# A change to a kernel

A Trainium2 kernel in raw Bass. Each change is traced through the code before it is run; then its result is given, and at the end why.

## The inputs

From the reference program:

~~~python
kernel_name = 'mk_decoder_preln_d1_seqx_r8_20c5a9'
~~~

The reference program's inputs, by name, type and shape:

~~~text
x: float32 [8, 128, 128]
ctx_1024: float32 [8, 128, 128]
L0_attn_Wq: float32 [128, 128]
L0_attn_Wk: float32 [128, 128]
L0_attn_Wv: float32 [128, 128]
L0_attn_Wo: float32 [128, 128]
L0_attn_log_c: float32 []
L0_attn_log_beta: float32 []
L0_xattn_igate_kernel: float32 [384, 4]
L0_xattn_igate_bias: float32 [4]
L0_xattn_fgate_kernel: float32 [384, 4]
L0_xattn_fgate_bias: float32 [4]
L0_xattn_outnorm_scale: float32 [128]
L0_ffn_router_w: float32 [8, 128]
L0_ffn_gate_w: float32 [8, 128, 256]
L0_ffn_gate_b: float32 [8, 256]
L0_ffn_up_w: float32 [8, 128, 256]
L0_ffn_up_b: float32 [8, 256]
L0_ffn_down_w: float32 [8, 256, 128]
L0_ffn_down_b: float32 [8, 128]
~~~

## The kernel

This version passes the check below. Parts that the changes do not touch are left out, as marked.

~~~python
import numpy as np
import concourse.bass as bass
from concourse import mybir
from contextlib import ExitStack
B, S, D = 8, 128, 128
NT = B * S
H, DH = 16, 8
XH, XD = 4, 32
E, F, FC = 8, 256, 2
CB = 4
NCH = B // CB
CT = CB * S
PB = 2
NP = B // PB
PT_ = PB * S
FRONT_AT = 13
HALF = S // 2
NU = 2 * B
UW = 768
SLOTS = 8
LN_EPS, ATT_EPS, HEAD_EPS = 1e-5, 1e-8, 1e-6
FAR = 1e30
C_ID = 0
C_BLK = 128
C_CM = 256
C_NSEL = 320
C_COL = C_NSEL + XH
(K_ONE, K_C, K_G1, K_G2, K_M3, K_M36, K_EPS, K_SEPS, K_R8, K_HALF, K_1, K_HEPS, K_EPSB) = range(13)
C_IOTA = C_COL + 16
C_TOT = C_IOTA + CB * E
B_ID = 0
B_SEL = 128
B_SEL2 = B_SEL + 8
B_MASK = B_SEL2 + 2 * S
B_SLOT = B_MASK + S
B_TOT = B_SLOT + 4
LN_SHIFT = float(np.exp(2 * (0.693 - 0.25)))
def constants():
# ... lines 39 to 60 left out
    c[:, C_IOTA:] = np.tile(np.arange(E), CB)[None, :]
# ... lines 62 to 73 left out
def head_rows():
    p = np.arange(128)
    return (8 * (p // 32 % 2) + 2 * (p % 4) + p // 64) * DH + p // 4 % DH
def stack_rows():
    r = np.zeros((128, 4, PT_), np.float32)
    row = np.arange(128)
    r[(row // DH % SLOTS == 6) & (row % DH >= 3) & (row % DH < 6)] = 1.0
    return r.astype(mybir.dt.np(mybir.dt.bfloat16))
def decoder_layer(nc, x, ctx, ctx_t, wq_t, wk_t, wv_t, wo_t, log_c, log_beta, ig_k, ig_b, fg_k, fg_b,
# ... lines 83 to 86 left out
    ALU, ACT, AX = mybir.AluOpType, mybir.ActivationFunctionType, mybir.AxisListType
    es = ExitStack()
    with es:
        def sb(name, shape, dt=fp32):
            return es.enter_context(nc.sbuf_tensor(name, shape, dt))
        def over(old, shape, dt=fp32, at=0):
            n = int(np.prod(shape[1:]))
            axes = " ".join("abcd"[:len(shape) - 1])
            flat = old[0:shape[0], at:at + n]
            flat = flat if dt == fp32 else flat.bitcast(dt)
            return flat.rearrange(f"p ({axes}) -> p {axes}", **dict(zip("abcd", shape[1:])))
        def sem(name):
            return es.enter_context(nc.semaphore(name))
        q_dram = nc.dram_tensor("q_split", [NP, 4, SLOTS, DH, 4, PT_], bf16, kind="Internal").ap()
        k_dram = nc.dram_tensor("k_split", [NP, SLOTS, 2, 2, DH, 4, PT_], bf16, kind="Internal").ap()
        n_dram = nc.dram_tensor("n_split", [NP, 2, 2, DH, 4, PT_], bf16, kind="Internal").ap()
        cf = sb("cf", [128, C_TOT])
        cb = sb("cb", [128, B_TOT], bf16)
        ident = cf[:, C_ID:C_ID + 128]
# ... lines 106 to 118 left out
        acc = ctx_sb
        ctx1 = sb("ctx1", [128, B, XH, XD + 1])
        wg_raw = sb("wg_raw", [128, 3, 36])
        wg = sb("wg", [128, 2, 36])
# ... lines 123 to 131 left out
        xn = sb("xn", [128, CB, D])
        xT = sb("xT", [128, NT])
        proj_mem = sb("proj_mem", [128, 8 * CT])
        qkf = over(proj_mem, [128, 2, CT])
        qk_sq = over(proj_mem, [128, 2, CT], at=2 * CT)
        wn = over(proj_mem, [128, 2, CT], at=4 * CT)
        r1 = over(proj_mem, [128, 2, CT], at=6 * CT)
        w1_mem = sb("w1_mem", [128, 2 * CT])
        w1 = over(w1_mem, [128, 2, CT])
        wd = over(proj_mem, [128, E * FC, D])
        u0 = sb("u0", [128, 2, CT], bf16)
        u1 = sb("u1", [128, 2, CT], bf16)
        split_mem = sb("split_mem", [128, NCH * SLOTS * CT])
        split = [split_mem[:, n * SLOTS * CT:(n + 1) * SLOTS * CT].bitcast(bf16)
                 .rearrange("p (s n t) -> p s n t", s=2, n=SLOTS) for n in range(NCH)]
        ctxT = over(split_mem, [128, NT], at=2048)
        ksl = sb("ksl", [128, CT], bf16)
        nsl = sb("nsl", [128, NCH, CT], bf16)
        vab = sb("vab", [128, B, 2, 144])
        sk_, sn_ = ([sb(f"{n}{k}", [128, 4, PT_], bf16) for k in range(2)] for n in ("stk", "stn"))
        sq_ = [sb(f"stq{k}", [128, 8 * PB, 2, HALF], bf16) for k in range(2)]
        v_st = [sb(f"v_st{k}", [128, PB, 144]) for k in range(2)]
        dist_mem = sb("dist_mem", [128, 10 * UW])
        e2 = over(dist_mem, [128, 2, UW])
        l1 = over(dist_mem, [128, 2, UW], at=2 * UW)
        sqn = sb("sqn", [128, UW])
        wt = over(dist_mem, [128, 2, UW], at=4 * UW)
        da = over(dist_mem, [128, 2, UW], at=6 * UW)
        prod = over(dist_mem, [128, 2, UW], at=8 * UW)
        lp = sb("lp", [128, UW])
        m_ge = sb("m_ge", [128, 2, UW], u8)
        m_gt = sb("m_gt", [128, 2, UW], u8)
        dist = sb("dist", [128, 4, UW])
        nm = sb("nm", [128, 8])
        nmr = sb("nmr", [128, 2, 8])
        nmp = sb("nmp", [128, 3, 8], bf16)
        shift = sb("shift", [128, 128], bf16)
        pT = sb("pT", [128, 2, UW])
        o_sb = sb("o_sb", [128, H, DH + 1])
        o_rec = sb("o_rec", [128, H])
        o_n = sb("o_n", [128, H, DH])
        oT = sb("oT", [128, 128])
        xblk = [over(split_mem, [128, CB, XH, S]), over(dist_mem, [128, CB, XH, S], at=4 * NT)]
        frow = over(split_mem, [36, 2, CT], at=3072)
        lf = over(proj_mem, [4, CT], at=4 * CT)
        cs = over(proj_mem, [4, CT], at=5 * CT)
        runmax_all = [over(w1_mem, [128, CT], at=c * CT) for c in range(NCH)]
        runmax = [t[0:4, :] for t in runmax_all]
        arow = over(proj_mem, [36, CT], at=7 * CT)
        aT = sb("aT", [128, NCH, CB, 36])
        enm = sb("enm", [128, NCH, CB, XH])
        dT = over(split_mem, [128, 2, XH, S], at=4096)
        cT = over(split_mem, [128, 2, XH, S], at=5120)
        hs = over(dist_mem, [128, CB, XH, XD + 1], at=6 * NT)
        hden = sb("hden", [128, 3, CB * XH])
        hn = over(split_mem, [128, CB * XH, XD], at=6144)
        hc = over(split_mem, [128, CB * XH, XD], at=6656)
        hq = over(split_mem, [128, CB * XH, XD], at=7168)
        hst = sb("hst", [128, 8, CB * XH])
        lg = sb("lg", [128, CB, E])
        top = sb("top", [128, CB, 8])
        topi = sb("topi", [128, CB, 8], u32)
        rt = sb("rt", [128, 5, CB, E])
        rsum = sb("rsum", [128, 4, CB])
        wts = sb("wts", [128, B, E])
        wtsT = sb("wtsT", [E, CT])
        x3T = over(dist_mem, [128, NT])
        xhi = sb("xhi", [128, NT], fp32r)
        xlo = sb("xlo", [128, NT], fp32r)
        whi = sb("whi", [128, 2, 2, F], fp32r)
        wlo = sb("wlo", [128, 2, 2, F], fp32r)
        sil = over(dist_mem, [128, 2, CT], at=3 * NT)
        hT = over(dist_mem, [128, 4, CT], at=4 * NT)
        P1 = es.enter_context(nc.psum_tensor("P1", [128, 2, 512], fp32))
        P2 = es.enter_context(nc.psum_tensor("P2", [128, 2, 512], fp32))
        P3 = es.enter_context(nc.psum_tensor("P3", [128, 2, 512], fp32))
        PO = es.enter_context(nc.psum_tensor("PO", [128, 512], fp32))
        PM = es.enter_context(nc.psum_tensor("PM", [128, 512], fp32))
        names = ("cf_in par_in cb_in wqkv_in misc_in ctx_in exp_in stack0 v0_in v1_in out_done "
                 "bn_done mv_done lnv_done r0_done nt_done xn_done tr_full xT_done "
                 "v_full nrm_full qkf_done sq_done v_done wn_done split_b split_c split_done low_done "
                 "par_a coef_done init_done chain_a chain_d chain_p "
                 "d2_full n1_full e2_done l1_done sqn_done wt_done lp_done ds_done pT_done shift_done oT_done "
                 "ge_done da_done sel_done prod_done dist_done nm_done o_copied o_done x1_done "
                 "gt_done causal_done nmT_full t_full pv_done oT_full wo_full "
                 "g_full abs_done l1p_done a_done rT_full aT_done enm_done ex_full dT_done cT_done "
                 "hs_done hq_done hr_done "
                 "lg_full lg_done re_done rexp_done wts_done wT_full wT_done bias_full acc_done xhl_done "
                 "w_ready whi_done gu_full sil_done h_done y_full y_done qk_full par_ln o_rec_done nm0_done nm1_done nm2_done nm3_done "
                 "qk2_full hh_full hc_done hvar_done xhi_done wg_done xblk0 passed blk_done zeroed").split()
        sm = {n: sem(n) for n in names}
# ... lines 223 to 226 left out
        class At:
            def __init__(self, i, k):
                self.i, self.k = i, k
            def __add__(self, d):
                return At(self.i, self.k + d)
            def __sub__(self, d):
                return At(self.i, self.k - d)
            def there(self):
                return self.i is not None or 0 <= self.k < NU
            def n(self, more=0):
                v = self.k + more
                if self.i is None:
                    return v if v > 0 else None
                assert v > 0, "a wait on a register stays above zero"
                return self.i * 4 + v
            def batch(self, more=0):
                v = 2 * (self.k // 4) + (self.k % 2) + more
                if self.i is None:
                    return v
                assert v > 0, "a wait on a register stays above zero"
                return self.i * 2 + v
            def ends_batch(self):
                return self.k % 4 >= 2 and self.there()
        def wait(eng, name, n):
            if n is None or (isinstance(n, int) and n <= 0):
                return
            eng.wait_ge(sm[name], n)
        def pass_waits(eng):
            eng.sem_inc(sm["passed"], 1)
        def steps(eng, step, first, last, lo, hi, front):
            for s in range(first, lo):
                step(At(None, s))
            with eng.Fori(0, (hi - lo + 1) // 4) as i:
                for j in range(4):
                    step(At(i, lo + j))
            for s in range(hi + 1, NU + 5):
                if s <= last:
                    step(At(None, s))
                if 0 <= s - FRONT_AT < 5:
                    front(0, s - FRONT_AT)
# ... lines 267 to 296 left out
        def linker(eng, name):
            count = [0]
            def link(ins):
                count[0] += 1
                ins.then_inc(sm[name], 1)
                eng.wait_ge(sm[name], count[0])
            return link
        NO = {(k, c): 2 * k + c for k in range(3) for c in range(NCH)}
        def chunk(t, c):
            return t[:, c * CB:(c + 1) * CB, :]
        def tok(t, c, b=None):
            return t[:, c * CT:(c + 1) * CT] if b is None else t[:, c * CT + b * S:c * CT + (b + 1) * S]
        def wide(t, *shape):
            return t.broadcast_to(list(shape))
        def load_stack(sp, bp, k):
            n = bass.ds(bp, 1)
            for j in range(2):
                r = slice(j * HALF, (j + 1) * HALF)
                q = q_dram[n, 2 * j + k].rearrange("a s d g (m t) -> (a s d) (g m) t", t=HALF)
                sp.dma_start(sq_[k][r, :, j, :], q).then_inc(stack_in[k], 16)
                sp.dma_start(sk_[k][r, :, :], k_dram[n, :, j, k].rearrange("a s d g t -> (a s) d (g t)")).then_inc(stack_in[k], 16)
                last = slice(j * HALF + HALF - DH, (j + 1) * HALF)
                sp.dma_start(sn_[k][last, :, :], n_dram[n, j, k].rearrange("a d g t -> (a d) (g t)")).then_inc(stack_in[k], 16)
        def load_values(sp, bp, k):
            sp.dma_start(v_st[k][:, :, :], vab[:, bass.ds(bp * PB, PB), k, :]).then_inc(sm[f"v{k}_in"], 16)
        def cross_bank(m):
            return (PO, PM)[m % 2] if m < CB else P1[:, m % 2, :]
        def back_banks(c):
            return (PM[:, :], PO[:, :]) if c == 0 else (P3[:, 0, :], P3[:, 1, :])
        @block.sync
        def _(sp):
# ... lines 328 to 380 left out
            def next_stack(bp, k):
                sp.wait_ge(sm["d2_full"], bp * 4 + (2 * k - 2))
                sp.wait_ge(sm["n1_full"], bp * 4 + (2 * k - 2))
                load_stack(sp, bp, k)
            def next_values(bp, k):
                sp.wait_ge(sm["pv_done"], bp * 4 + (2 * k - 2))
                load_values(sp, bp, k)
            for k in range(2):
# ... lines 389 to 401 left out
        def _(pool):
# ... lines 403 to 444 left out
            def zeros(s):
                if s == 5:
                    for n in range(NP):
                        pool.wait_ge(stored[n], 96)
                    pool.memset(arow[:, :], 0.0)
                    pool.memset(w1_mem[:, :], 0.0)
                    pool.memset(xblk[0][:, :, :, :], 0.0).then_inc(sm["xblk0"], 1)
# ... lines 452 to 460 left out
            pool.wait_ge(sm["ctx_in"], 32)
            pool.tensor_copy(ctx1[:, :, :, 0:XD], ctx_sb[:, :, :].rearrange("p b (h d) -> p b h d", h=XH)).then_inc(sm["par_a"], 1)
            pool.wait_ge(sm["exp_in"], 48)
            def prepare(z, e, slot):
                w = wgu[:, bass.ds(e, 1), :, :].rearrange("p a g f -> p (a g f)")
                hi = whi[:, slot].rearrange("p g f -> p (g f)")
                lo = wlo[:, slot].rearrange("p g f -> p (g f)")
                if not isinstance(z, int) or z >= 2:
                    pool.wait_ge(sm["gu_full"], z * 2 - 2)
                pool.tensor_copy(hi, w).then_inc(sm["whi_done"], 1)
                pool.wait_ge(sm["whi_done"], z + 1)
                pass_waits(pool)
                pool.tensor_tensor(lo, w, hi, ALU.subtract).then_inc(sm["w_ready"], 1)
# ... lines 474 to 482 left out
        def _(act):
            link = linker(act, "chain_a")
            A = act.activation
            act.preload_act_table_set("natural_log_exp_and_others")
            def parameters():
                act.wait_ge(sm["cf_in"], 16)
                act.wait_ge(sm["par_in"], 32)
                link(A(par_w[:, 0, :], par[:, :], ACT.Abs))
                link(A(par_w[:, 1, :], par_w[:, 0, :], ACT.Exp, scale=-1.0))
                A(par_w[:, 2, :], par_w[:, 1, :], ACT.Ln, bias=col(K_1)).then_inc(sm["par_ln"], 1)
            def rstd_start(n, var, eps, done, before, store):
                act.wait_ge(sm[before], n)
                link(A(store[0], var, ACT.Ln, bias=eps))
                A(store[1], store[0], ACT.Exp, scale=-0.5).then_inc(sm[done], 1)
            def norm_rstd(n):
                wait(act, "xn_done", CB * (n - 1))
                rstd_start(CB * (n + 1), mv[:, n % 2, :, 1], eps_col[:, :], "r0_done", "mv_done",
                           (rs[:, n % 2, 0, :], rs[:, n % 2, 1, :]))
            def evacuate_xT(n, src, dst):
                act.wait_ge(sm["tr_full"], n + 1)
                A(dst, src, ACT.Copy).then_inc(sm["xT_done"], 1)
            act.wait_ge(sm["init_done"], 1)
            norm_rstd(NO[0, 0])
            parameters()
            evacuate_xT(NO[0, 0], PM[:, :], tok(xT, 0))
            norm_rstd(NO[0, 1])
            for c in range(NCH):
                wait(act, "split_b", 2 * c)
                wait(act, "nrm_full", 2 * c)
                for s in range(2):
                    act.wait_ge(sm["qk_full"], 2 * c + s + 1)
                    sign = 1.0 if s == 0 else -2.0
                    A(split[c][:, s, 0:3, :] if s == 0 else split[c][:, s, 1:6:2, :],
                      P1[:, s, :].unsqueeze(1).broadcast_to([128, 3, CT]), ACT.Copy, scale=sign)
                    A(qkf[:, s, :], P1[:, s, :], ACT.Copy, scale=sign).then_inc(sm["qkf_done"], 1)
                    A(qk_sq[:, s, :], P1[:, s, :], ACT.Square).then_inc(sm["sq_done"], 1)
                if c == 0:
                    evacuate_xT(NO[0, 1], PM[:, :], tok(xT, 1))
                act.wait_ge(sm["v_full"], c + 1)
                act.wait_ge(sm["init_done"], 2)
                for k in range(2):
                    va = vab[:, c * CB:(c + 1) * CB, k, 0:72].rearrange("p b (h n) -> p b h n", n=DH + 1)
                    A(va[:, :, :, 0:DH], P3[:, 0, :].rearrange("p (b k h n) -> p b k h n", b=CB, k=2, h=8)[:, :, k, :, :],
                      ACT.Copy)
                    for i in range(2):
                        vb = vab[:, c * CB:(c + 1) * CB, k, 72 + 36 * i:108 + 36 * i].rearrange(
                            "p b (j q n) -> p b j q n", j=2, q=2)
                        lo = P3[0:HALF, 0, :].rearrange("p (b m q j n) -> p b m q j n", b=CB, m=4, q=2, j=2)
                        hi = P3[HALF:128, 1, 0:256].rearrange("p (b m j n) -> p b m j n", b=CB, m=4, j=2)
                        A(vb[0:HALF, :, :, 0, 0:DH], lo[:, :, 2 * k + i, 0, :, :], ACT.Copy)
                        last = A(vb[HALF:128, :, :, 1, 0:DH], hi[:, :, 2 * k + i, :, :], ACT.Copy)
                last.then_inc(sm["v_done"], 1)
                act.wait_ge(sm["coef_done"], 1)
                wait(act, "split_done", c)
                for s in range(2):
                    act.wait_ge(sm["nrm_full"], 2 * c + s + 1)
                    bias = {} if s == 0 else {"bias": col(K_C)}
                    A(u0[:, s, :], P2[:, s, :], ACT.Identity, scale=coef[:, :], **bias)
                    A(wn[:, s, :], P2[:, s, :], ACT.Identity, scale=coef[:, :], **bias).then_inc(sm["wn_done"], 1)
            def step(s):
                u, t = s + 1, s - 3
                p = u.k % 2
                ps1, ps2 = (P[:, :, 0:384] for P in (P1, P2))
                def row(t, w=None):
                    r = t[:, :] if w is None else t[:, w, :]
                    return r.rearrange("p (i n) -> p i n", i=2)
                if u.there():
                    wait(act, "d2_full", u.n(1))
                    for w in ("l1_done", "ge_done", "prod_done", "gt_done"):
                        wait(act, w, u.n(-1))
                    A(row(e2, p), ps1, ACT.Relu).then_inc(sm["e2_done"], 1)
                x = s - 5
                if x.ends_batch():
                    act.wait_ge(sm["oT_full"], x.batch(1))
                    A(oT[:, :], PM[:, 0:128], ACT.Copy).then_inc(sm["oT_done"], 1)
                if u.there():
                    wait(act, "e2_done", u.n(1))
                    wait(act, "da_done", u.n(-1))
                    A(l1[:, p, :], e2[:, p, :], ACT.Ln, scale=LN_SHIFT, bias=col(K_SEPS)).then_inc(sm["l1_done"], 1)
                if t.there():
                    wait(act, "t_full", t.n(1))
                    wait(act, "pv_done", t.n(-1))
                    A(row(pT, t.k % 2), P3[:, :, 0:384], ACT.Exp, scale=nbeta[:, :]).then_inc(sm["pT_done"], 1)
                if u.there():
                    wait(act, "n1_full", u.n(1))
                    wait(act, "wt_done", u.n())
                    A(row(sqn), ps2, ACT.Square, scale=col(K_R8), bias=col(K_R8)).then_inc(sm["sqn_done"], 1)
                if s.there():
                    wait(act, "prod_done", s.n(1))
                    wait(act, "ds_done", s.n())
                    A(lp[:, :], prod[:, s.k % 2, :], ACT.Ln, scale=16.0).then_inc(sm["lp_done"], 1)
                if u.there():
                    wait(act, "sqn_done", u.n(1))
                    wait(act, "prod_done", u.n(-1))
                    A(wt[:, p, :], sqn[:, :], ACT.Square, bias=col(K_HALF)).then_inc(sm["wt_done"], 1)
                t = s - 2
                if t.there():
                    wait(act, "nmT_full", t.n(1))
                    wait(act, "t_full", t.n())
                    A(shift[0:24, :], PM[0:24, 0:64].bitcast(bf16), ACT.Copy).then_inc(sm["shift_done"], 1)
                if s.there():
                    wait(act, "lp_done", s.n(1))
                    wait(act, "t_full", s.n(-3))
                    A(dist[:, s.k % 4, :], lp[:, :], ACT.Exp, scale=0.5).then_inc(sm["ds_done"], 1)
            def front(c, k):
                n = NO[1, c]
                if k == 0:
                    norm_rstd(n)
                if k == 2:
                    act.wait_ge(sm["xblk0"], c + 1)
                    act.wait_ge(sm["tr_full"], n + 1)
                    A(tok(xT, c), P1[:, 0, :], ACT.Copy).then_inc(sm["xT_done"], 1)
                    for h in range(XH):
                        r = slice(h * XD, (h + 1) * XD)
                        last = A(xblk[c][r, :, h, :], P1[r, 0, :].rearrange("p (b s) -> p b s", b=CB), ACT.Copy)
                    last.then_inc(sm["blk_done"], 1)
                if k == 3:
                    act.wait_ge(sm["g_full"], c + 1)
                    fr = slice(32, 36)
                    wait(act, "a_done", c)
                    A(frow[fr, 0, :], P1[fr, 1, :], ACT.Abs, bias=gb[fr, :]).then_inc(sm["abs_done"], 1)
                    act.wait_ge(sm["abs_done"], c + 1)
                    link(A(frow[fr, 0, :], frow[fr, 0, :], ACT.Exp, scale=-1.0))
                    A(frow[fr, 0, :], frow[fr, 0, :], ACT.Ln, bias=col(K_1, fr)).then_inc(sm["l1p_done"], 1)
                if k == 4:
                    act.wait_ge(sm["rT_full"], c + 1)
                    A(aT[:, c, :, :], P1[:, 0, 0:144].rearrange("p (b n) -> p b n", b=CB), ACT.Copy).then_inc(sm["aT_done"], 1)
                    act.wait_ge(sm["aT_done"], c + 1)
                    A(enm[:, c, :, :], aT[:, c, :, 32:36], ACT.Exp, scale=-1.0).then_inc(sm["enm_done"], 1)
            def row(m):
                if m < B:
                    act.wait_ge(sm["ex_full"], m + 1)
                    wait(act, "cT_done", m - 1)
                    for h in range(XH):
                        last = A(dT[:, m % 2, h, :], P3[:, m % 2, h * S:(h + 1) * S], ACT.Exp,
                                 bias=aT[:, m // CB, m % CB, h:h + 1])
                    last.then_inc(sm["dT_done"], 1)
            def back(c, k):
# ... lines 621 to 624 left out
                if k == 1:
                    rstd_start(c + 1, hst[:, 2, :], col(K_HEPS), "hr_done", "hvar_done", (hst[:, 3, :], hst[:, 4, :]))
                if k == 2:
                    norm_rstd(n)
                if k == 4:
                    evacuate_xT(n, back_banks(c)[0], tok(x3T, c))
                    act.wait_ge(sm["xT_done"], n + 1)
                    A(tok(xhi, c), tok(x3T, c), ACT.Copy).then_inc(sm["xhi_done"], 1)
                if k == 5:
                    act.wait_ge(sm["re_done"], c + 1)
                    A(rt[:, 2, :, :], rt[:, 1, :, :], ACT.Exp).then_inc(sm["rexp_done"], 1)
                if k == 6:
                    act.wait_ge(sm["wT_full"], c + 1)
                    wait(act, "bias_full", c)
                    A(wtsT[:, :], back_banks(c)[0][0:E, :], ACT.Copy).then_inc(sm["wT_done"], 1)
            def silu(z, e):
                for f in range(FC):
                    n = z * 2 + (f + 1)
                    act.wait_ge(sm["gu_full"], n)
                    wait(act, "h_done", n - 2)
                    P = (P1, P2)[f]
                    pass_waits(act)
                    A(sil[:, f, :], P[:, 0, :], ACT.Silu,
                      bias=gub[:, 0, bass.ds(e * FC + f, 1)]).then_inc(sm["sil_done"], 1)
# ... lines 649 to 653 left out
        def _(dve):
            link = linker(dve, "chain_d")
            V = dve
            V.memset(sq_[0][:, :, :, :], 0.0)
            V.memset(sq_[1][:, :, :, :], 0.0).then_inc(sm["zeroed"], 1)
            def parameters():
                dve.wait_ge(sm["par_in"], 32)
                dve.wait_ge(sm["cf_in"], 16)
                link(V.tensor_scalar(par_w[:, 3, :], par[:, :], 0.0, None, ALU.max))
                dve.wait_ge(sm["par_ln"], 1)
                link(V.tensor_tensor(par_w[:, 3, :], par_w[:, 3, :], par_w[:, 2, :], ALU.add))
                V.tensor_scalar(nbeta[:, :], par_w[:, 3, 1:2], 0.5, -0.25, ALU.add, ALU.mult)
                V.scalar_tensor_tensor(coef[:, :], par_w[:, 3, 0:1], col(K_C), col(K_ONE), ALU.mult,
                                       ALU.add).then_inc(sm["coef_done"], 1)
            def refine(var, eps, r0, t, r):
                link(V.tensor_tensor(t, r0, r0, ALU.mult))
                link(V.scalar_tensor_tensor(t, var, eps, t, ALU.add, ALU.mult))
                link(V.tensor_scalar(t, t, -0.5, 1.5, ALU.mult, ALU.add))
                link(V.tensor_tensor(r, r0, t, ALU.mult))
            def norm_stats(n, src, c):
                p = n % 2
                for b in range(CB):
                    last = V.bn_stats(bst[:, p, b, :], src[:, c * CB + b, :])
                link(last)
                for b in range(CB):
                    V.bn_aggr(mv[:, p, b, :], bst[:, p, b, :]).then_inc(sm["mv_done"], 1)
            def norm_rows(n, src, c):
                p = n % 2
                dve.wait_ge(sm["r0_done"], n + 1)
                refine(mv[:, p, :, 1], LN_EPS, rs[:, p, 1, :], rs[:, p, 2, :], rs[:, p, 4, :])
                wait(dve, "tr_full", n)
                for b in range(CB):
                    V.tensor_scalar(xn[:, b, :], src[:, c * CB + b, :], mv[:, p, b, 0:1], rs[:, p, 4, b:b + 1],
                                    ALU.subtract, ALU.mult).then_inc(sm["xn_done"], 1)
            for c in range(NCH):
                dve.wait_ge(x_in[c], 16)
# ... lines 690 to 692 left out
                    parameters()
            for c in range(NCH):
                for s in range(2):
                    sp_ = split[c][:, s]
                    first = sp_[:, s, :]
                    mid = sp_[:, 3:5, :] if s == 0 else sp_[:, 2:5:2, :]
                    dve.wait_ge(sm["qkf_done"], 2 * c + s + 1)
                    wait(dve, "low_done", 2 * c)
                    V.tensor_tensor(r1[:, s, :], qkf[:, s, :], first, ALU.subtract).then_inc(sm["split_b"], 1)
                    dve.wait_ge(sm["split_b"], 2 * c + s + 1)
                    V.tensor_copy(mid, r1[:, s, :].unsqueeze(1).broadcast_to([128, 2, CT])).then_inc(sm["split_c"], 1)
                for s in range(2):
                    dve.wait_ge(sm["wn_done"], 2 * c + s + 1)
                    link(V.scalar_tensor_tensor(w1[:, s, :], u0[:, s, :], col(K_G1), wn[:, s, :], ALU.mult, ALU.add))
                    link(V.tensor_copy(u1[:, s, :], w1[:, s, :]))
                    dst = split[c][:, 0, 6, :] if s == 0 else ksl[:, :]
                    link(V.scalar_tensor_tensor(dst, u1[:, s, :], col(K_G2), w1[:, s, :], ALU.mult, ALU.add))
                V.tensor_scalar(split[c][:, 1, 7, :], ksl[:, :], col(K_M3), None, ALU.mult)
                V.tensor_scalar(nsl[:, c, :], ksl[:, :], col(K_M36), None, ALU.mult).then_inc(sm["split_done"], 1)
            def step(s):
                def row(t, w):
                    return t[:, w, :].rearrange("p (i n) -> p i n", i=2)
                n1 = P2[:, :, 0:384]
                low, far, near = s - 2, s - 1, s + 1
                if s.there():
                    p = s.k % 2
                    wait(dve, "l1_done", s.n(1))
                    wait(dve, "sqn_done", s.n(1))
                    wait(dve, "dist_done", s.n(-1))
                    V.scalar_tensor_tensor(row(da, p), row(l1, p), 2.0, n1, ALU.mult, ALU.add).then_inc(sm["da_done"], 1)
                    wait(dve, "ge_done", s.n(1))
                    wait(dve, "wt_done", s.n(1))
                    pass_waits(dve)
                    V.copy_predicated(row(wt, p), row(m_ge, p), n1).then_inc(sm["sel_done"], 1)
                if s.there():
                    wait(dve, "sel_done", s.n(1))
                    wait(dve, "lp_done", s.n(-1))
                    V.scalar_tensor_tensor(prod[:, p, :], e2[:, p, :], ATT_EPS, wt[:, p, :], ALU.add,
                                           ALU.mult).then_inc(sm["prod_done"], 1)
                if low.there():
                    wait(dve, "causal_done", low.n(1))
                    d = row(dist, low.k % 4)
                    m = nm[:, :].rearrange("p (i q) -> p i q", i=2)
                    V.tensor_reduce(m[:, :, 0:2], d[:, :, 0:256].rearrange("p i (j n) -> p i j n", j=2), AX.X, ALU.min,
                                    negate=True)
                    V.tensor_reduce(m[:, :, 2:4], d[:, :, 256:384].rearrange("p i (j n) -> p i j n", j=2), AX.X, ALU.min,
                                    negate=True).then_inc(sm["nm0_done"], 1)
                if low.there():
                    wait(dve, "nm0_done", low.n(1))
                    wait(dve, "nmT_full", low.n())
                    V.tensor_copy(nmp[:, 0, :], nm[:, :]).then_inc(sm["nm1_done"], 1)
                t = s - 5
                if t.ends_batch():
                    dve.wait_ge(sm["wo_full"], t.batch(1))
                    b = bass.ds(t.batch(1) - 1, 1)
                    V.tensor_tensor(x1[:, b, :].rearrange("p a d -> p (a d)"), PM[:, 0:128],
                                    x_sb[:, b, :].rearrange("p a d -> p (a d)"), ALU.add).then_inc(sm["x1_done"], 1)
                if near.there():
                    wait(dve, "e2_done", near.n(1))
                    wait(dve, "sel_done", near.n(-1))
                    V.tensor_scalar(m_ge[:, near.k % 2, :], e2[:, near.k % 2, :], ATT_EPS, 0.01, ALU.add,
                                    ALU.is_ge).then_inc(sm["ge_done"], 1)
                if low.there():
                    wait(dve, "nm1_done", low.n(1))
                    V.tensor_tensor(nmr[:, 0, :], nm[:, :], nmp[:, 0, :], ALU.subtract).then_inc(sm["nm2_done"], 1)
                if low.there():
                    wait(dve, "nm2_done", low.n(1))
                    V.tensor_copy(nmp[:, 1, :], nmr[:, 0, :]).then_inc(sm["nm3_done"], 1)
                    wait(dve, "nm3_done", low.n(1))
                    V.tensor_tensor(nmp[:, 2, :], nmr[:, 0, :], nmp[:, 1, :], ALU.subtract).then_inc(sm["nm_done"], 1)
                if far.there():
                    wait(dve, "ds_done", far.n(1))
                    wait(dve, "gt_done", far.n(1))
                    wait(dve, "da_done", far.n(1))
                    pass_waits(dve)
                    V.copy_predicated(dist[:, far.k % 4, :], m_gt[:, far.k % 2, :], da[:, far.k % 2, :]).then_inc(sm["dist_done"], 1)
                t = s - 4
                if t.ends_batch():
                    wait(dve, "pv_done", t.n(1))
                    bl = t.k % 2
                    o = PO[:, bl * 144:(bl + 1) * 144].rearrange("p (h n) -> p h n", n=DH + 1)
                    V.tensor_copy(o_sb[:, :, :], o).then_inc(sm["o_copied"], 1)
                    dve.wait_ge(sm["o_copied"], t.batch(1))
                    V.reciprocal(o_rec[:, :], o_sb[:, :, DH]).then_inc(sm["o_rec_done"], 1)
                    dve.wait_ge(sm["o_rec_done"], t.batch(1))
                    V.tensor_tensor(o_n[:, :, :], o_sb[:, :, 0:DH],
                                    o_rec[:, :].unsqueeze(2).broadcast_to([128, H, DH]), ALU.mult).then_inc(sm["o_done"], 1)
            def front(c, k):
                n = NO[1, c]
                if k == 0:
                    if c == 0:
                        dve.wait_ge(sm["misc_in"], 160)
                        link(V.tensor_copy(wg[:, 0, :], wg_raw[:, 0, :]))
                        V.tensor_tensor(wg[:, 1, :], wg_raw[:, 1, :], wg_raw[:, 2, :], ALU.add).then_inc(sm["wg_done"], 1)
                    dve.wait_ge(sm["x1_done"], CB * (c + 1))
                    norm_stats(n, x1, c)
                if k == 1:
                    norm_rows(n, x1, c)
                if k == 3:
                    fr = slice(32, 36)
                    dve.wait_ge(sm["abs_done"], c + 1)
                    link(V.tensor_scalar(frow[fr, 1, :], P1[fr, 1, :], gb[fr, :], 0.0, ALU.add, ALU.min))
                    dve.wait_ge(sm["l1p_done"], c + 1)
                    link(V.tensor_tensor(lf[:, :], frow[fr, 1, :], frow[fr, 0, :], ALU.subtract))
                    for b in range(CB):
                        cols = slice(b * S, (b + 1) * S)
                        last = V.tensor_tensor_scan(cs[:, cols], col(K_1, slice(0, 4)).to_broadcast([4, S]), lf[:, cols], 0.0, ALU.mult, ALU.add)
                    link(last)
                    wait(dve, "rT_full", c)
                    dve.wait_ge(sm["xblk0"], 1)
                    link(V.scalar_tensor_tensor(arow[0:4, :], P1[0:4, 1, :], gb[0:4, :], cs[:, :], ALU.add, ALU.subtract))
                    for b in range(CB):
                        cols = slice(b * S, (b + 1) * S)
                        last = V.tensor_tensor_scan(runmax[c][:, cols], arow[0:4, cols], arow[0:4, cols], -3e38, ALU.max, ALU.max)
                    link(last)
                    V.tensor_tensor(arow[32:36, :], cs[:, :], runmax[c][:, :], ALU.add).then_inc(sm["a_done"], 1)
            def row(m):
                if m < B:
                    dve.wait_ge(sm["qk2_full"], m + 1)
                    dve.wait_ge(sm["dT_done"], m + 1)
                    wait(dve, "hh_full", m - 1)
                    V.scalar_tensor_tensor(cT[:, m % 2].rearrange("p h s -> p (h s)"), P2[:, m % 2, :], XD ** -0.5,
                                           dT[:, m % 2].rearrange("p h s -> p (h s)"), ALU.mult,
                                           ALU.mult).then_inc(sm["cT_done"], 1)
                if m > 0:
                    dve.wait_ge(sm["hh_full"], m)
                    V.tensor_copy(hs[:, (m - 1) % CB, :, :],
                                  cross_bank(m - 1)[:, 0:132].rearrange("p (h n) -> p h n", h=XH)).then_inc(sm["hs_done"], 1)
            def back(c, k):
                n = NO[2, c]
                full = [128, CB * XH, XD]
                if k == 0:
                    dve.wait_ge(sm["hs_done"], CB * (c + 1))
                    dve.wait_ge(sm["enm_done"], c + 1)
                    hall = hs[:, :, :, :].rearrange("p b h n -> p (b h) n")
                    enm_ = enm[:, c, :, :].rearrange("p b h -> p (b h)")
                    link(V.scalar_tensor_tensor(hden[:, 0, :], hall[:, :, XD], -1.0, enm_, ALU.mult, ALU.max))
                    link(V.tensor_tensor(hden[:, 0, :], hden[:, 0, :], hall[:, :, XD], ALU.max))
                    link(V.tensor_scalar(hden[:, 1, :], hden[:, 0, :], 1e-6, None, ALU.add))
                    link(V.reciprocal(hden[:, 2, :], hden[:, 1, :]))
                    link(V.tensor_tensor(hn[:, :, :], hall[:, :, 0:XD], hden[:, 2, :].unsqueeze(2).broadcast_to(full), ALU.mult))
                    link(V.tensor_reduce(hst[:, 0, :], hn[:, :, :], AX.X, ALU.add))
                    link(V.tensor_scalar(hst[:, 1, :], hst[:, 0, :], 1.0 / XD, None, ALU.mult))
                    V.tensor_tensor(hc[:, :, :], hn[:, :, :], hst[:, 1, :].unsqueeze(2).broadcast_to(full), ALU.subtract).then_inc(sm["hc_done"], 1)
                if k == 1:
                    dve.wait_ge(sm["hq_done"], c + 1)
                    link(V.tensor_reduce(hst[:, 5, :], hq[:, :, :], AX.X, ALU.add))
                    V.tensor_scalar(hst[:, 2, :], hst[:, 5, :], 1.0 / XD, None, ALU.mult).then_inc(sm["hvar_done"], 1)
                if k == 2:
                    dve.wait_ge(sm["hr_done"], c + 1)
# ... lines 843 to 853 left out
                if k == 5:
# ... lines 855 to 875 left out
                    link(V.reciprocal(rsum[:, 3, :], rsum[:, 2, :]))
                    V.tensor_tensor(chunk(wts, c), rt[:, 4, :, :], rsum[:, 3, :].unsqueeze(2).broadcast_to(all_), ALU.mult).then_inc(sm["wts_done"], 1)
                if k == 7:
                    dve.wait_ge(sm["bias_full"], c + 1)
                    V.tensor_tensor(chunk(acc, c), chunk(x2, c), back_banks(c)[1].rearrange("p (b d) -> p b d", b=CB),
                                    ALU.add).then_inc(sm["acc_done"], 1)
            def hidden(z, e, slot):
                for f in range(FC):
                    dve.wait_ge(sm["sil_done"], z * 2 + (f + 1))
                    if not isinstance(z, int) or z >= 2:
                        dve.wait_ge(sm["y_full"], z - 1)
                    V.scalar_tensor_tensor(hT[:, 2 * slot + f, :], (P1, P2)[f][:, 1, :],
                                           gub[:, 1, bass.ds(e * FC + f, 1)], sil[:, f, :], ALU.add,
                                           ALU.mult).then_inc(sm["h_done"], 1)
            def weigh(z, e, c, slot):
                dve.wait_ge(sm["y_full"], z + 1)
                if not isinstance(z, int) or z >= 1:
                    dve.wait_ge(sm["y_done"], z)
                P = (PO, PM)[slot]
                for b in range(CB):
                    t = c * CB + b
                    last = V.scalar_tensor_tensor(acc[:, t, :], P[:, b * D:(b + 1) * D], wts[:, t, bass.ds(e, 1)],
                                                  acc[:, t, :], ALU.mult, ALU.add)
                last.then_inc(sm["y_done"], 1)
# ... lines 900 to 911 left out
        def _(pe):
            def mm(out_, lhsT, rhs, start=True, stop=True, **more):
                return nc.tensor.matmul(out_, lhsT, rhs, start=start, stop=stop, **more)
            def transpose_rows(n, P):
                pe.wait_ge(sm["xn_done"], CB * (n + 1))
                for b in range(CB):
                    last = mm(P[:, b * S:(b + 1) * S], xn[:, b, :], ident, is_transpose=True)
                last.then_inc(sm["tr_full"], 1)
# ... lines 920 to 922 left out
            for c in range(NCH):
# ... lines 924 to 926 left out
                for s, w in enumerate((wq_sb, wk_sb)):
                    wait(pe, "sq_done", 2 * c)
                    mm(P1[:, s, :], w[:, :], tok(xT, c)).then_inc(sm["qk_full"], 1)
                if c == 0:
                    transpose_rows(NO[0, 1], PM)
# ... lines 932 to 938 left out
                for s in range(2):
                    pe.wait_ge(sm["sq_done"], 2 * c + s + 1)
                    mm(P2[:, s, :], headblk, qk_sq[:, s, :]).then_inc(sm["nrm_full"], 1)
            def scores(u, P, right, done):
                k, bl = u.k % 4 // 2, u.k % 2
                keys = bl * S
                for g in range(4):
                    i, j = g // 2, g % 2
                    q = [sq_[k][:, (g * PB + bl) * 2 + m].rearrange("p h t -> p (h t)") for m in range(2)]
                    mm(P[:, i, j * S:(j + 1) * S], q[1], right[k][:, g, keys:keys + S])
                    last = mm(P[:, i, 2 * S + j * HALF:2 * S + (j + 1) * HALF], q[0], right[k][:, g, keys:keys + HALF])
                last.then_inc(sm[done], 1)
            def pair_count(u, each):
                m = (u.k // 4 + 1) * each
                return m if u.i is None else u.i * each + m
            def step(s):
# ... lines 955 to 970 left out
                if t.ends_batch():
                    pe.wait_ge(sm["oT_done"], t.batch(1))
                    mm(PM[:, 0:128], oT[:, :], wo_sb[:, :]).then_inc(sm["wo_full"], 1)
                t = s - 3
                if t.there():
                    wait(pe, "pT_done", t.n(1))
                    k, bl = t.k % 4 // 2, t.k % 2
                    pe.wait_ge(sm[f"v{k}_in"], pair_count(t, 16))
                    v = t.k % 4
                    if v == 0:
                        o = t.batch()
                    elif v == 3:
                        o = t.batch()
                    else:
                        o = None
                    if o is not None:
                        wait(pe, "o_copied", o)
                    out_ = PO[:, bl * 144:(bl + 1) * 144]
                    for i in range(2):
                        for j in range(2):
                            for h in range(2):
                                head = 2 * (4 * k + 2 * i + j) + h
                                hl = 2 * (2 * i + j) + h
                                w = pT[:, t.k % 2, i * 384 + j * S + h * HALF:i * 384 + j * S + (h + 1) * HALF]
                                mm(out_[HALF:128, head * 9:head * 9 + 9], w, v_st[k][:, bl, hl * 9:hl * 9 + 9])
                        for h in range(2):
                            w = pT[:, t.k % 2, i * 384 + 2 * S + h * HALF:i * 384 + 2 * S + (h + 1) * HALF]
# ... lines 998 to 1000 left out
                            if dst is None:
                                dst = out_[0:HALF, (first - 1) * 9:(first - 1) * 9 + 36].rearrange(
                                    "p (q n) -> p q n", n=18)[:, :, 9:18]
                            at = 72 + 36 * i + 18 * h
                            last = mm(dst, w, v_st[k][:, bl, at:at + 18].rearrange("p (q n) -> p q n", q=2))
                    last.then_inc(sm["pv_done"], 1)
                t = s - 2
                if t.there():
                    wait(pe, "nm_done", t.n(1))
                    wait(pe, "shift_done", t.n())
                    x_ = s - 5
                    if x_.ends_batch():
                        wait(pe, "x1_done", x_.batch(1))
                    mm(PM[0:24, 0:64].bitcast(bf16), nmp[:, :, :].rearrange("p a b -> p (a b)"), ident_b,
                       is_transpose=True).then_inc(sm["nmT_full"], 1)
                t = s - 2
                if t.there():
                    wait(pe, "shift_done", t.n(1))
                    wait(pe, "pT_done", t.n())
                    for i in range(2):
                        for q in range(3):
                            cols = slice(q * S, (q + 1) * S)
                            mm(P3[:, i, cols], dist[:, t.k % 4, i * 384 + q * S:i * 384 + (q + 1) * S], ident,
                               stop=False, is_transpose=True)
                            at = B_SEL + 4 * i + q
                            pick = cb[:, at:at + 1].to_broadcast([128, S]) if q < 2 \
                                else cb[:, B_SEL2 + i * S:B_SEL2 + (i + 1) * S]
                            last = mm(P3[:, i, cols], pick, shift[:, :], start=False)
                    last.then_inc(sm["t_full"], 1)
                t = s - 4
                if t.ends_batch():
                    pe.wait_ge(sm["o_done"], t.batch(1))
                    u2 = s - 2
                    if u2.there():
                        wait(pe, "shift_done", u2.n(1))
                    xd = s - 5
                    if t.k % 4 == 3:
                        pe.wait_ge(sm["x1_done"], t.batch())
                    mm(PM[:, 0:128], o_n[:, :, :].rearrange("p h n -> p (h n)"), ident, is_transpose=True).then_inc(sm["oT_full"], 1)
            pe.wait_ge(sm["init_done"], 2)
            pe.wait_ge(sm["cb_in"], 16)
            pe.wait_ge(sm["misc_in"], 160)
            def front(c, k):
                if k == 1:
                    wait(pe, "e2_done", NU)
                    wait(pe, "aT_done", c)
                    transpose_rows(NO[1, c], P1[:, 0, :])
                if k == 2:
                    pe.wait_ge(sm["ctx_in"], 32)
                    pe.wait_ge(sm["wg_done"], 1)
                    pe.wait_ge(sm["xT_done"], NO[1, c] + 1)
                    wait(pe, "a_done", c)
                    mm(P1[0:36, 1, :], wg[:, 0, :], tok(xT, c), stop=False)
                    mm(P1[0:36, 1, :], wg[:, 1, :], tok(ctxT, c), start=False).then_inc(sm["g_full"], 1)
                if k == 4:
                    pe.wait_ge(sm["blk_done"], c + 1)
                    pe.wait_ge(sm["a_done"], c + 1)
                    for b in range(CB):
                        last = mm(P1[:, 0, b * 36:(b + 1) * 36], arow[:, b * S:(b + 1) * S], ident[0:36, 0:36], is_transpose=True)
                    last.then_inc(sm["rT_full"], 1)
            def row(m):
                c, b = m // CB, m % CB
                if m < B:
                    if m == 0:
                        pe.wait_ge(sm["pT_done"], NU)
                        pe.wait_ge(sm["sel_done"], NU)
                        pe.wait_ge(sm["par_a"], 1)
                        pe.wait_ge(sm["o_copied"], B)
                        pe.wait_ge(sm["x1_done"], B)
                    wait(pe, "dT_done", m - 1)
                    for h in range(XH):
                        mm(P3[:, m % 2, h * S:(h + 1) * S], ident_b, cb[:, B_MASK:B_MASK + S], stop=False)
                        pick = cf[:, C_NSEL + h:C_NSEL + h + 1].to_broadcast([128, S])
                        last = mm(P3[:, m % 2, h * S:(h + 1) * S], pick, runmax_all[c][:, b * S:(b + 1) * S],
                                  start=False)
                    last.then_inc(sm["ex_full"], 1)
                    wait(pe, "cT_done", m - 1)
                    mm(P2[:, m % 2, :], tok(ctxT, c, b), xblk[c][:, b].rearrange("p h s -> p (h s)")).then_inc(sm["qk2_full"], 1)
                if m > 0:
                    k = m - 1
                    if k == CB:
                        pe.wait_ge(sm["aT_done"], NCH)
                    pe.wait_ge(sm["cT_done"], k + 1)
                    wait(pe, "hs_done", k - 1)
                    for h in range(XH):
                        last = mm(cross_bank(k)[:, h * 33:(h + 1) * 33], cT[:, k % 2, h, :], ctx1[:, k, h, :])
                    last.then_inc(sm["hh_full"], 1)
            def back(c, k):
                T, U = back_banks(c)
# ... lines 1090 to 1092 left out
                if k == 4:
                    pe.wait_ge(sm["xT_done"], NO[2, c] + 1)
                    for b in range(CB):
                        last = mm(U[:, b * E:(b + 1) * E], tok(x3T, c, b), rw[:, :])
                    last.then_inc(sm["lg_full"], 1)
                if k == 6:
                    pe.wait_ge(sm["wts_done"], c + 1)
                    for b in range(CB):
                        last = mm(T[0:E, b * S:(b + 1) * S], wts[:, c * CB + b, :], ident, is_transpose=True)
                    last.then_inc(sm["wT_full"], 1)
                if k == 7:
# ... lines 1104 to 1108 left out
            def gate_up(z, c, slot):
# ... lines 1110 to 1115 left out
                for f in range(FC):
                    wait(pe, "h_done", z * 2 + (f - 1))
                    P = (P1, P2)[f]
# ... lines 1119 to 1124 left out
            def down(z, e, slot):
# ... lines 1126 to 1130 left out
                P = (PO, PM)[slot]
# ... lines 1132 to 1148 left out
def kernel(**inputs):
# ... lines 1150 to 1171 left out
    args = [nc.dram_tensor(n, v.shape, mybir.dt.from_np(v.dtype), kind="ExternalInput").ap() for n, v in arrays.items()]
    out = nc.dram_tensor("out", (B, S, D), mybir.dt.float32, kind="ExternalOutput").ap()
# ... lines 1174 to 1177 left out
~~~

## The check

Each version is built for the chip and then run in the instruction-level simulator with its race detector on. The run must end, and the outputs must be finite and agree with the reference within bounds. A version can fail by a data race, a semaphore race, a deadlock, NaN or inf, wrong values, a read of memory that it has not written, or a refusal by the build. The simulator fills memory that was never written with NaN and refuses most reads of bytes that still belong to an earlier tile.

## Change 1, to the kernel above

~~~diff
--- before.py
+++ after.py
@@ -169,7 +169,7 @@
         pT = sb("pT", [128, 2, UW])
         o_sb = sb("o_sb", [128, H, DH + 1])
         o_rec = sb("o_rec", [128, H])
-        o_n = sb("o_n", [128, H, DH])
+        o_n = sb("o_n", [128, PB, H, DH])
         oT = sb("oT", [128, 128])
         xblk = [over(split_mem, [128, CB, XH, S]), over(dist_mem, [128, CB, XH, S], at=4 * NT)]
         frow = over(split_mem, [36, 2, CT], at=3072)
@@ -187,7 +187,7 @@
         hn = over(split_mem, [128, CB * XH, XD], at=6144)
         hc = over(split_mem, [128, CB * XH, XD], at=6656)
         hq = over(split_mem, [128, CB * XH, XD], at=7168)
-        hst = sb("hst", [128, 8, CB * XH])
+        hst = over(dist_mem, [128, 8, CB * XH], at=6 * NT + 640)
         lg = sb("lg", [128, CB, E])
         top = sb("top", [128, CB, 8])
         topi = sb("topi", [128, CB, 8], u32)
@@ -551,10 +551,6 @@
                     for w in ("l1_done", "ge_done", "prod_done", "gt_done"):
                         wait(act, w, u.n(-1))
                     A(row(e2, p), ps1, ACT.Relu).then_inc(sm["e2_done"], 1)
-                x = s - 5
-                if x.ends_batch():
-                    act.wait_ge(sm["oT_full"], x.batch(1))
-                    A(oT[:, :], PM[:, 0:128], ACT.Copy).then_inc(sm["oT_done"], 1)
                 if u.there():
                     wait(act, "e2_done", u.n(1))
                     wait(act, "da_done", u.n(-1))
@@ -563,6 +559,10 @@
                     wait(act, "t_full", t.n(1))
                     wait(act, "pv_done", t.n(-1))
                     A(row(pT, t.k % 2), P3[:, :, 0:384], ACT.Exp, scale=nbeta[:, :]).then_inc(sm["pT_done"], 1)
+                x = s - 5
+                if x.ends_batch():
+                    act.wait_ge(sm["oT_full"], x.batch(1))
+                    A(oT[:, :], PM[:, 0:128], ACT.Copy).then_inc(sm["oT_done"], 1)
                 if u.there():
                     wait(act, "n1_full", u.n(1))
                     wait(act, "wt_done", u.n())
@@ -714,6 +714,14 @@
                     return t[:, w, :].rearrange("p (i n) -> p i n", i=2)
                 n1 = P2[:, :, 0:384]
                 low, far, near = s - 2, s - 1, s + 1
+                t = s - 4
+                if t.ends_batch():
+                    wait(dve, "pv_done", t.n(1))
+                    bl = t.k % 2
+                    if bl:
+                        wait(dve, "o_done", t.batch())
+                    o = PO[:, bl * 144:(bl + 1) * 144].rearrange("p (h n) -> p h n", n=DH + 1)
+                    V.tensor_copy(o_sb[:, :, :], o).then_inc(sm["o_copied"], 1)
                 if s.there():
                     p = s.k % 2
                     wait(dve, "l1_done", s.n(1))
@@ -724,6 +732,9 @@
                     wait(dve, "wt_done", s.n(1))
                     pass_waits(dve)
                     V.copy_predicated(row(wt, p), row(m_ge, p), n1).then_inc(sm["sel_done"], 1)
+                if t.ends_batch():
+                    dve.wait_ge(sm["o_copied"], t.batch(1))
+                    V.reciprocal(o_rec[:, :], o_sb[:, :, DH]).then_inc(sm["o_rec_done"], 1)
                 if s.there():
                     wait(dve, "sel_done", s.n(1))
                     wait(dve, "lp_done", s.n(-1))
@@ -737,6 +748,10 @@
                                     negate=True)
                     V.tensor_reduce(m[:, :, 2:4], d[:, :, 256:384].rearrange("p i (j n) -> p i j n", j=2), AX.X, ALU.min,
                                     negate=True).then_inc(sm["nm0_done"], 1)
+                if t.ends_batch():
+                    dve.wait_ge(sm["o_rec_done"], t.batch(1))
+                    V.tensor_tensor(o_n[:, bl, :, :], o_sb[:, :, 0:DH],
+                                    o_rec[:, :].unsqueeze(2).broadcast_to([128, H, DH]), ALU.mult).then_inc(sm["o_done"], 1)
                 if low.there():
                     wait(dve, "nm0_done", low.n(1))
                     wait(dve, "nmT_full", low.n())
@@ -766,17 +781,6 @@
                     wait(dve, "da_done", far.n(1))
                     pass_waits(dve)
                     V.copy_predicated(dist[:, far.k % 4, :], m_gt[:, far.k % 2, :], da[:, far.k % 2, :]).then_inc(sm["dist_done"], 1)
-                t = s - 4
-                if t.ends_batch():
-                    wait(dve, "pv_done", t.n(1))
-                    bl = t.k % 2
-                    o = PO[:, bl * 144:(bl + 1) * 144].rearrange("p (h n) -> p h n", n=DH + 1)
-                    V.tensor_copy(o_sb[:, :, :], o).then_inc(sm["o_copied"], 1)
-                    dve.wait_ge(sm["o_copied"], t.batch(1))
-                    V.reciprocal(o_rec[:, :], o_sb[:, :, DH]).then_inc(sm["o_rec_done"], 1)
-                    dve.wait_ge(sm["o_rec_done"], t.batch(1))
-                    V.tensor_tensor(o_n[:, :, :], o_sb[:, :, 0:DH],
-                                    o_rec[:, :].unsqueeze(2).broadcast_to([128, H, DH]), ALU.mult).then_inc(sm["o_done"], 1)
             def front(c, k):
                 n = NO[1, c]
                 if k == 0:
@@ -1036,7 +1040,7 @@
                     xd = s - 5
                     if t.k % 4 == 3:
                         pe.wait_ge(sm["x1_done"], t.batch())
-                    mm(PM[:, 0:128], o_n[:, :, :].rearrange("p h n -> p (h n)"), ident, is_transpose=True).then_inc(sm["oT_full"], 1)
+                    mm(PM[:, 0:128], o_n[:, t.k % 2, :, :].rearrange("p h n -> p (h n)"), ident, is_transpose=True).then_inc(sm["oT_full"], 1)
             pe.wait_ge(sm["init_done"], 2)
             pe.wait_ge(sm["cb_in"], 16)
             pe.wait_ge(sm["misc_in"], 160)
~~~

### Trace

1. Hunks in order:
- `o_n` becomes `[128, PB, H, DH]`, two halves.
- `hst` becomes an overlay of `dist_mem` at `6 * NT + 640`.
- ACT `step`: the `oT` copy (PM, `oT_full`, `oT_done`) moves behind l1 and pT.
- DVE `step`: the PO to `o_sb` copy moves to the top, with a new `o_done` wait for `bl` 1.
- DVE: the reciprocal goes behind sel.
- DVE: the multiply goes behind the first reductions and writes `o_n[:, bl]`.
- DVE: the old tail block is removed.
- PE: the transpose reads `o_n[:, t.k % 2]`.

2. Space. `o_n` grows from 512 to 1024 bytes per partition, and the private `hst` of 8*16*4 = 512 bytes disappears. The sum is unchanged.

3. Where does `hst` lie? 6*1024+640 = 6784, plus 128 words gives 6784..6912, inside 7680. `hs` is 4*4*33 = 528 words at 6144..6672. `hT` and `xblk[1]` are 4096..6144, `sil` 3072..4096, `x3T` 0..1024. `da` ends at 6144. Only `prod[0]`, 6144..6912, shares those bytes. No overlap with anything live in the back phase.

4. Can `prod` still be read when `hst` is first written? The visible reader is ACT's Ln into `lp`. Exp into `dist` waits `lp_done` s.n(1), and DVE's last distance select waits `ds_done` for unit 15, count 16. DVE has thus observed both last Ln reads before `row` and `back`. DVE's own `prod` writes precede them through `prod_done`. `hst` row 0 is written before row 1 reads it; row 5 before row 2; row 2 before ACT's `hvar_done` read. Some of `back` is left out, but the name and shape are unchanged. Closed by `wait(dve, "ds_done", far.n(1))`.

5. Is `o_sb` overwritten under the old multiply? Units 2 and 3 give batches 0 and 1.
- Unit 2: DVE step 6 copies, inverts and multiplies; `o_done` is 1.
- Unit 3: step 7 copies at the top, before that step's x1. The old order had x1 (through `wo_full`, `oT_done`, `oT_full`, `o_done`) in front. The new `wait(dve, "o_done", t.batch())` gives 1, exactly batch 0's multiply, so `o_sb` and `o_rec` are free.
- Unit 6: step 10, `bl` 0, no new wait. Batch 1's x1 ran in step 8 after `wo_full` 2, which follows `o_done` 2. Ordered.
- Middle trips repeat this with i*2. For a register, `batch()` has v = 2*(k//4)+1, above zero, so the assert holds.
- Last: unit 15 in step 19 waits `o_done` 7.

6. Is `o_n[bl]` rewritten while PE reads it? Batch 2 (unit 6) is multiplied in step 10; batch 0's transpose is covered by `wo_full` 1, seen by x1 in step 7. Batch 3 in step 11 follows x1 of batch 1 in step 8. PE picks `t.k % 2`, the same half as `bl`, after `o_done` t.batch(1). Indices agree.

7. Do the names hold? `t = s - 4` stays until `t = s - 5` before the x1 block; the multiply stands ahead of that. `bl` is set under the same condition. RAW links `o_copied` and `o_rec_done` are kept, which matters because the Trainium skill says the VectorE DRAIN does not make a same-engine read after write safe.

8. PO bank: may PE write while DVE copies? Copy of unit 2 waits `pv_done` 3; PV of unit 3 waits `o_copied` 1; PV of unit 4 waits `o_copied` 2. Copy of unit 3 waits `pv_done` 4. No simultaneous access.

9. PM: may the later ACT read meet another writer? PE step s writes the transpose for s-4 last; in step s+1 `wo` waits `oT_done`, and nmT comes after it. `shift` is read by ACT itself and PE waits `shift_done` before the transpose. x1 is waited before nmT. Ordered as before.

10. Does the moved DVE wait close a cycle? DVE step s waits PV(s-4), PE step s-1. That PV needs pT(s-4) in ACT step s-1, which needs `t_full`(s-4) from PE step s-2 and `da`(s-1) from DVE step s-1. All are earlier. The oT copy in ACT step s now sits behind l1, needing `da`(s-1), and pT(s-3), needing `t_full` from PE step s-1; PE's `wo` in step s can wait for it. PE lines 955 to 970 are left out, so the unit of `scores` ahead of PV is not visible; only n1(s+1) issued in step s-1 would wait on sel(s) and close a cycle. The printed lines show none.

11. The tail: `front` on PE step 14 waits `e2_done` 16, first operation of ACT step 14. `row(0)` waits `o_copied` 8 and `x1_done` 8, still reached. Nothing new.

12. The riskiest new access is the early rewrite of `o_sb` in unit 3, closed by `wait(dve, "o_done", t.batch())`; next is `hst` on `prod[0]`, closed by `ds_done`. A pass is expected, with the hidden PE order as the remaining doubt.

Verdict before the run: it passes the check (chance of passing: 86 in 100).

### Result

The version passed the check.

## Why change 1 passed

A near version failed with a data race:

~~~text
RaceCondition: Single-core race (core 0)
WRITE(o_n) without proper synchronization with prior op READ(o_n) which is PE instruction #282, but this WRITE is only synchronized with PE instructions through #268.
Prior Instruction I-2738 :  PE Matmult wait:S[shift_done]>=R[PE_tmp_2717] out=[dt.float32@PM_set:[[512, 128], [1, 128]]] in=[dt.float32@cf_set:[[372, 128], [1, 128]], dt.float32@o_n_set:[[128, 128], [1, 128]]] start_tensor_calc=True stop_tensor_calc=True is_transpose=True tile_size=(128, 128) tile_position=(0, 0)  update:S[oT_full]++1
[cut]
~~~

From that version to this one:

~~~diff
--- before.py
+++ after.py
@@ -170,5 +170,5 @@
         o_sb = sb("o_sb", [128, H, DH + 1])
         o_rec = sb("o_rec", [128, H])
-        o_n = sb("o_n", [128, H, DH])
+        o_n = sb("o_n", [128, PB, H, DH])
         oT = sb("oT", [128, 128])
         xblk = [over(split_mem, [128, CB, XH, S]), over(dist_mem, [128, CB, XH, S], at=4 * NT)]
@@ -188,5 +188,5 @@
         hc = over(split_mem, [128, CB * XH, XD], at=6656)
         hq = over(split_mem, [128, CB * XH, XD], at=7168)
-        hst = sb("hst", [128, 8, CB * XH])
+        hst = over(dist_mem, [128, 8, CB * XH], at=6 * NT + 640)
         lg = sb("lg", [128, CB, E])
         top = sb("top", [128, CB, 8])
@@ -719,4 +719,6 @@
                     wait(dve, "pv_done", t.n(1))
                     bl = t.k % 2
+                    if bl:
+                        wait(dve, "o_done", t.batch())
                     o = PO[:, bl * 144:(bl + 1) * 144].rearrange("p (h n) -> p h n", n=DH + 1)
                     V.tensor_copy(o_sb[:, :, :], o).then_inc(sm["o_copied"], 1)
@@ -749,5 +751,5 @@
                 if t.ends_batch():
                     dve.wait_ge(sm["o_rec_done"], t.batch(1))
-                    V.tensor_tensor(o_n[:, :, :], o_sb[:, :, 0:DH],
+                    V.tensor_tensor(o_n[:, bl, :, :], o_sb[:, :, 0:DH],
                                     o_rec[:, :].unsqueeze(2).broadcast_to([128, H, DH]), ALU.mult).then_inc(sm["o_done"], 1)
                 if low.there():
@@ -1039,5 +1041,5 @@
                     if t.k % 4 == 3:
                         pe.wait_ge(sm["x1_done"], t.batch())
-                    mm(PM[:, 0:128], o_n[:, :, :].rearrange("p h n -> p (h n)"), ident, is_transpose=True).then_inc(sm["oT_full"], 1)
+                    mm(PM[:, 0:128], o_n[:, t.k % 2, :, :].rearrange("p h n -> p (h n)"), ident, is_transpose=True).then_inc(sm["oT_full"], 1)
             pe.wait_ge(sm["init_done"], 2)
             pe.wait_ge(sm["cb_in"], 16)
~~~

The easiest place to break is `o_n`. For unit 3, DVE now multiplies in step 7 ahead of that step's x1 add, whose `wo_full` wait (count 1) was what proved batch 0's transpose finished: `wo_full` follows `oT_done`, which follows `oT_full`. In the starting kernel the multiply stood after x1, so one `o_n` was safe.

Here `V.tensor_tensor(o_n[:, bl, :, :], ...` writes half 1 while PE may still read half 0 through `o_n[:, t.k % 2, :, :]`. Half 0 is rewritten in step 10 (unit 6), after step 7's x1 covered batch 0; half 1 in step 11, after step 8's x1 covered batch 1.

The near version has the early multiply with a single `o_n`. Its message names that pair: WRITE(o_n) against the PE Matmult that reads `o_n_set` and updates `oT_full`, instruction #282, with the writer synchronized only through #268. The unit is not printed; likely an odd one, since even batches come after the covering x1. The added `o_done` wait cannot order PE, because DVE itself increments it.

The deciding rule, that a write needs an ordering with the earlier read, comes from the message; the missing wait comes from the code.

On a chip. No chip run of this version is shown, and a pass in the simulator leaves that open.

The trace in hindsight. The forecast was right, and step 6 decided it by tracing both halves of `o_n`. Step 12 ranked `o_sb` and `hst` as riskiest, while the near run broke on `o_n`.

Step 10 is false in "needs ... `da`(s-1) from DVE step s-1": in ACT step s-1, `u.n(-1)` is s-1, so the last unit needed is `da`(s-2), from DVE step s-2. The order still holds.

Step 9 is false in "`shift` is read by ACT itself": ACT reads `PM[0:24, 0:64]` and writes `shift`.

Step 10 and part of step 9 rested on left-out PE lines, and step 4 on a partly hidden `back`. The pass settles the deadlock doubt and the `hst` overlay for the simulator. Whether the `o_done` wait is needed is not run alone.

To carry over. When a producer is moved earlier in a software-pipelined step, find which later block's wait had proved the other engine's read complete; then count, per buffer half, whether that wait still precedes each rewrite.
